# A change to a kernel

A Trainium2 kernel in raw Bass. Each change is traced through the code before it is run; then its result is given, and at the end why.

## The inputs

From the reference program:

~~~python
kernel_name = 'mk_vit_tower_d2_tok_img512_r4_47bc6d'
~~~

The reference program's inputs, by name, type and shape:

~~~text
x: float32 [128, 3, 176, 208]
L0_tok_W: float32 [128, 768]
L0_tok_b: float32 [128]
L0_tok_cls_token: float32 [1, 1, 128]
L0_tok_pos_emb: float32 [1, 144, 1]
L0_attn_ln_w: float32 [128]
L0_attn_ln_b: float32 [128]
L0_attn_in_proj_w: float32 [768, 128]
L0_attn_in_proj_b: float32 [768]
L0_attn_conv_w: float32 [256, 1, 4]
L0_attn_conv_b: float32 [256]
L0_attn_delta_w: float32 [256, 128]
L0_attn_delta_b: float32 [256]
L0_attn_state_mix: float32 [256]
L0_attn_skip_scale: float32 [256]
L0_attn_out_proj_w: float32 [128, 256]
L0_attn_out_proj_b: float32 [128]
L0_ffn_mr_w: float32 [3, 128, 128]
L0_ffn_mr_b: float32 [3, 128]
L0_ffn_mv_w: float32 [3, 128, 128]
L0_ffn_mv_b: float32 [3, 128]
L0_ffn_mv_alpha: float32 [3]
L0_ffn_gate_w: float32 [128, 8]
L0_ffn_gate_b: float32 [8]
L0_ffn_e_w1: float32 [8, 128, 512]
L0_ffn_e_b1: float32 [8, 512]
L0_ffn_e_w2: float32 [8, 512, 128]
L0_ffn_e_b2: float32 [8, 128]
L0_ffn_ln1_g: float32 [128]
L0_ffn_ln1_b: float32 [128]
L0_ffn_ln2_g: float32 [128]
L0_ffn_ln2_b: float32 [128]
L0_ffn_ln3_g: float32 [128]
L0_ffn_ln3_b: float32 [128]
L1_attn_w_qkv: float32 [128, 384]
L1_attn_b_qkv: float32 [384]
L1_attn_w_out: float32 [128, 128]
L1_attn_b_out: float32 [128]
L1_ffn_Wg: float32 [128, 16]
L1_ffn_bg: float32 [16]
L1_ffn_We: float32 [16, 128, 128]
L1_ffn_be: float32 [16, 128]
~~~

## The kernel

This version passes the check below. Parts that the changes do not touch are left out, as marked.

~~~python
from contextlib import ExitStack
import numpy as np
import concourse.bass as bass
from concourse import mybir
F32 = mybir.dt.float32
I32 = mybir.dt.int32
BF16 = mybir.dt.bfloat16
ALU = mybir.AluOpType
ACT = mybir.ActivationFunctionType
AX_X = mybir.AxisListType.X
D = 128
PATCH = 16
# ... lines 13 to 15 left out
NPATCH = GW * GH
S = NPATCH + 1
IMGS = 4
T = IMGS * S
T2 = T // 2
G = 96
NG = T // G
E = 8
FF = 512
FC = FF // 128
BLK = 256
BR = 4
CB = BLK // 128
HEADS = 8
HD = D // HEADS
QH = 4
WIN = 32
QB = 16
NQB = S // QB
KW = 128
STARTS = (0, S - KW)
NWIN = len(STARTS)
QK = 2 * WIN + QB
UB = 4
# ... lines 40 to 45 stand in the diff
for _name, _n in (("ln_w", 1), ("ln_b", 1), ("in_b", 8), ("conv_w", 8), ("conv_b", 2), ("state_mix", 2),
# ... lines 47 to 59 left out
def sizes(images):
    tokens = images * S
# ... lines 62 to 65 left out
def const_rows(images):
    tokens, region, blocks = sizes(images)
# ... lines 68 to 75 left out
    where, at = {}, 0
# ... lines 77 to 80 left out
def const_tiles():
    p = np.arange(128)
    band = np.full((128, NQB, QK), OUT, np.float32)
    for b in range(NQB):
        q = b * QB + np.arange(128) % QB
        key = first_key(b) + np.arange(QK)
        ok = abs(key[None, :] - q[:, None]) <= WIN
# ... lines 88 to 93 stand in the diff
        "before": (p[:, None] < p[None, :])[:, :G] - 1.0,
        "ones": np.ones((128, 128)),
        "head_rows": (p[:, None] // HD == np.arange(HEADS)[None, :]),
        "band": band.reshape(128, -1),
    }
    where, at = {}, 0
# ... lines 100 to 102 left out
    return where, np.concatenate([np.asarray(v, np.float32) for v in parts.values()], axis=1)
def build(nc, images, a):
    tokens, REGION, NB = sizes(images)
    ITERS = images // (2 * IMGS)
# ... lines 107 to 110 left out
    with ExitStack() as ctx:
        def sem(name):
            return ctx.enter_context(nc.semaphore(name))
        def sems(name):
# ... lines 115 to 122 stand in the diff
             for s in range(2)]
# ... lines 124 to 137 left out
        def C(name):
            o, n = cw[name]
            return cst[:, o:o + n]
        def R(name):
            o, n = rw[name]
            return crow[:, o:o + n]
        def V(name, k=0):
            o, n = COLS[name]
            return col[:, o + k:o + k + 1]
# ... lines 147 to 155 stand in the diff
        w_qkv, w_att, w_g = sb("w_qkv", [128, 3 * D]), sb("w_att", [128, D]), sb("w_g", [128, E2])
        q_neg, att_bias, shift3 = sb("q_neg", [128, 1]), sb("att_bias", [128, 1]), sb("shift3", [128, 1])
# ... lines 158 to 164 stand in the diff
        prep_pe = sem("prep_pe")
# ... lines 166 to 168 left out
        def first(n):
            return isinstance(n, int) and n == 0
        def hold(eng, s, value):
            eng.wait_ge(s, value)
            eng.sem_inc(held["pool" if eng is nc.gpsimd else "sync"], 1)
# ... lines 174 to 192 left out
        def pair(name, shape, dt=F32, where=None):
            return [sb(f"{name}{s}", shape, dt, where or mem_a) for s in range(2)]
# ... lines 195 to 200 left out
        acc = [[sb(f"acc{s}{c}", [128, T], F32, mem_a) for c in range(2)] for s in range(2)]
        h1, x2 = pair("h1", [128, T]), pair("x2", [128, T])
        x0, x1, pre, sqf, rf = (sb(name, [128, T], F32, mem_a) for name in ("x0", "x1", "pre", "sqf", "rf"))
# ... lines 204 to 213 stand in the diff
        slot_i = pair("slot_i", [G, 2 * NG], I32)
        PROJ, DELTA, DRIVE, GATE = (0, 3), (1, 4), (2, 5), (6, 7)
        x_landed = sems("x_landed")
# ... lines 217 to 221 left out
        conv, delta_ready, drive_ready = sems("conv"), sem("delta_ready"), sem("drive_ready")
        scanned, summed, gated = sem("scanned"), sems("summed"), sem("gated")
        out_done, h1_ready, h1_stored = sem("out_done"), sem("h1_ready"), sems("h1_stored")
# ... lines 225 to 230 left out
        logvar3, rstd3, x2_step, x2_stored = sem("logvar3"), sem("rstd3"), sem("x2_step"), sems("x2_stored")
# ... lines 232 to 239 stand in the diff
        def pooled_bank(bank):
# ... lines 241 to 251 left out
        def row_range(i, s):
            return bass.DynSlice((2 * i + s) * G, G)
# ... lines 254 to 256 left out
        class Item:
            def __init__(self, n, s):
                self.n, self.s = n, s
            def upto(self, per, k):
                return per * (2 * self.n + self.s) + k
            def old(self, k):
                return not isinstance(self.n, int) or 2 * self.n + self.s >= k
# ... lines 264 to 270 left out
        def a_sync(sp):
            for dst, src in ((cst, "cst"), (crow, "crow"), (col, "col"), (row, "row"), (w_tok, "w_tok"),
                             (w_in, "w_in"), (w_out, "w_out"), (w_mr, "w_mr"), (w_mv, "w_mv"), (w_gate, "w_gate")):
                src = a[src]
                if src.shape[0] == 1:
                    src = src.to_broadcast([128, src.shape[1]])
                sp.dma_start(dst[:], src).then_inc(loaded, 16)
# ... lines 278 to 280 left out
            def step(x, y, z, w):
                if x and x.more(2):
                    hold(sp, tok_done, x.upto(2, 2))
                    load(x.n + 1, x.s)
                if y:
                    hold(sp, h1_ready, y.upto(1, 1))
# ... lines 287 to 294 stand in the diff
            for s in range(2):
                sp.wait_ge(h1_stored[s], 16 * ITERS)
                sp.wait_ge(x2_stored[s], 16 * ITERS)
# ... lines 298 to 362 left out
            step(v.tensor_tensor(w_mr[:, 0, :], w_mr[:, 0, :], C("ident"), ALU.add))
# ... lines 364 to 393 left out
                last = nc.tensor.transpose(A0[:, 0, r * D:(r + 1) * D], w_mr[:, r, :], C("ident"))
# ... lines 395 to 445 left out
                nc.tensor.matmul(dst, C("before")[0:G, :], by_group(picks[z.s][:]), start=True, stop=False)
# ... lines 447 to 552 left out
        def a_scalar(act):
# ... lines 554 to 570 left out
            def step(x, y, z, w):
# ... lines 572 to 609 left out
                if y:
# ... lines 611 to 613 left out
                    nc.scalar.activation(two(rf[:]), both(A0), ACT.Ln, bias=eps_col[:, 0:1]).then_inc(logvar1, 1)
# ... lines 615 to 619 left out
                if z:
                    act.wait_ge(turned, z.upto(1, 1))
# ... lines 622 to 628 stand in the diff
                    unit_out(x, 2, B0)
                    unit_proj(x, 3, A1)
# ... lines 631 to 638 stand in the diff
                        act.wait_ge(pre_ready, y.upto(1, 0))
# ... lines 640 to 647 left out
                if z:
                    act.wait_ge(route_step, z.upto(ROUTE, 14))
                    nc.scalar.activation(wexp[z.s][:], wexp[z.s][:], ACT.Exp).then_inc(wexp_done, 1)
# ... lines 651 to 662 left out
        def a_vector(v):
# ... lines 664 to 698 left out
            def step(x, y, z, w):
# ... lines 700 to 742 left out
                if y:
# ... lines 744 to 747 left out
                    v.tensor_reduce(pool2[:], p2, AX_X, ALU.add).then_inc(pool_step, 1)
                if z:
                    route_first(v, z, A0)
                if y:
                    v.wait_ge(pool_step, y.upto(3, 2))
# ... lines 753 to 759 stand in the diff
                    route_mask(v, z)
# ... lines 761 to 767 stand in the diff
                    route_pairs(v, z)
# ... lines 769 to 795 left out
        def over_e(ap):
            return ap.unsqueeze(2).to_broadcast([G, NG, E])
        def route_after(v, z, k):
            v.wait_ge(route_step, z.upto(ROUTE, k))
        def route_first(v, z, bank):
            s = z.s
            v.wait_ge(turned, z.upto(1, 1))
            v.tensor_tensor(logit[s][:], logit_bank(bank).rearrange("p (g e) -> p g e", e=E),
                            RR("gate_b")[0:G, :].unsqueeze(1).to_broadcast([G, NG, E]), ALU.add
                            ).then_inc(route_step, 1)
            route_after(v, z, 1)
# ... lines 807 to 821 stand in the diff
            v.scalar_tensor_tensor(out=lmask[s][:], in0=pick1[s][:], scalar=-3e38, in1=logit[s][:],
                                   op0=ALU.mult, op1=ALU.add).then_inc(route_step, 1)
            route_after(v, z, 7)
            v.tensor_reduce(top2[s][:], lmask[s][:], AX_X, ALU.max).then_inc(route_step, 1)
            route_after(v, z, 8)
            v.tensor_tensor(cand[s][:], lmask[s][:], over_e(top2[s][:]), ALU.is_equal).then_inc(route_step, 1)
        def route_pairs(v, z):
            s = z.s
            route_after(v, z, 12)
            v.tensor_tensor(by_group(picks[s][:]), pick1[s][:], pick2[s][:], ALU.add).then_inc(route_step, 1)
            v.tensor_tensor(wexp[s][:], top2[s][:], top1[s][:], ALU.subtract).then_inc(route_step, 1)
            route_after(v, z, 13)
            v.tensor_tensor_scan(upto_g[s][:], within[:], picks[s][:], 0.0, ALU.mult, ALU.add).then_inc(route_step, 1)
        def route_ranks(v, z, bank):
# ... lines 836 to 838 left out
            if z.old(1):
                v.wait_ge(chosen_new, z.upto(1, 0))
            v.tensor_tensor(chosen[:], chosen[:], by_group(upto_g[s][:])[:, NG - 1, :], ALU.add).then_inc(chosen_new, 1)
            v.tensor_tensor(cand[s][:], rank_bank(bank), R("first")[0:G, :].unsqueeze(1).to_broadcast([G, NG, E]),
                            ALU.add).then_inc(route_step, 1)
            for choice, pick in ((0, pick1), (1, pick2)):
                route_after(v, z, 16 + 2 * choice)
                v.tensor_tensor(logit[s][:], cand[s][:], pick[s][:], ALU.mult).then_inc(route_step, 1)
                route_after(v, z, 17 + 2 * choice)
                v.tensor_reduce(slot[s][:, choice * NG:(choice + 1) * NG], logit[s][:], AX_X, ALU.add
                                ).then_inc(route_step, 1)
# ... lines 850 to 868 stand in the diff
                pool.wait_ge(unit_act, x.upto(8, DRIVE[c] + 1))
                pool.tensor_tensor(unit[x.s][DELTA[c]][:], unit[x.s][DELTA[c]][:], unit[x.s][DRIVE[c]][:], ALU.mult
                                   ).then_inc(drive_ready, 1)
            def step(x, y, z, w):
                if x:
# ... lines 874 to 882 left out
# ... lines 883 to 890 stand in the diff
                            pool.indirect_dma_start(
                                out=expert_in[:, :],
                                out_offset=bass.IndirectOffsetOnAxis(ap=slot_i[z.s][:, n:n + 1], axis=0),
                                in_=rows[z.s][:, g, :], in_offset=None).then_inc(scattered[z.s], 16)
            a_steps(pool, step)
            for s in range(2):
# ... lines 897 to 919 stand in the diff
        loaded_c, c_ready, bias_done = sem("loaded_c"), sem("c_ready"), sem("bias_done")
        in_turned, xt_ready, hid_done, hid_ready = (sems("in_turned"), sems("xt_ready"), sems("hid_done"),
                                                    sems("hid_ready"))
        y_done, rows_out_ready = sems("y_done"), sems("rows_out_ready")
        HK = 3
        TB = [P[s][0][:, 0, 0:BLK] for s in range(2)]
        YB = [P[s][0][:, 0, BLK:2 * BLK] for s in range(2)]
        HB = [[P[s][0][:, 1, 0:BLK], P[s][1][:, 0, 0:BLK], P[s][1][:, 1, 0:BLK]] for s in range(2)]
        GROUPS = NB // BR
        class Block:
            def __init__(self, i, q):
                self.n, self.q, self.s, self.k = BR * i + q, q, q % 2, (BR // 2) * i + q // 2
                self.i = i
            def first(self):
                return first(self.k)
        def following(b):
            return Block(b.i, b.q + 1) if b.q + 1 < BR else Block(b.i + 1, 0)
        def b_sync(sp):
            for dst, src in ((w_qkv, "w_qkv"), (w_att, "w_att"), (w_g, "w_g")):
                sp.dma_start(dst[:], a[src]).then_inc(loaded_c, 16)
            sp.wait_ge(tails_ready, 1)
            for e in range(E + 1):
                if e < E:
                    n = sp.value_load(tails[0:1, e:e + 1], min_val=0, max_val=tokens)
# ... lines 944 to 950 stand in the diff
            for s in range(2):
                sp.wait_ge(scattered[s], 16 * 2 * NG * ITERS)
# ... lines 953 to 958 stand in the diff
                             ).then_inc(r_landed[b.q], 16)
                if not first(b.i):
# ... lines 961 to 980 stand in the diff
            pe.wait_ge(slots_ready, LAST + 1)
            nc.tensor.matmul(YB[0][:, 0:E], C("ones")[0:G, :], chosen[:], start=True, stop=True).then_inc(count_done, 1)
# ... lines 983 to 991 stand in the diff
                    pe.wait_ge(w_landed[b.q], 16 * b.i + 16)
                    pe.wait_ge(xt_ready[b.s], b.k + 1)
                if c >= HK:
                    pe.wait_ge(hid_ready[b.s], FC * b.k + c + 1 - HK)
                nc.tensor.matmul(HB[b.s][c % HK], w_blk[b.q][:, c * 128:(c + 1) * 128], x_t[b.s][:], start=True, stop=True
                                 ).then_inc(hid_done[b.s], 1)
            def outputs(b):
                for t in range(CB):
                    for c in range(FC):
                        if t == 0:
                            pe.wait_ge(hid_ready[b.s], FC * b.k + c + 1)
                        last = nc.tensor.matmul(YB[b.s][:, t * 128:(t + 1) * 128],
# ... lines 1004 to 1041 left out
        def b_vector(v):
            n = [0]
            def chain(ins):
                n[0] += 1
# ... lines 1046 to 1051 stand in the diff
            v.tensor_copy(tails[:], count[0:1, :]).then_inc(tails_ready, 1)
            chain(v.tensor_tensor(over[:], count[:].unsqueeze(2).to_broadcast([128, E, KMAX]),
                                  R("kblk").unsqueeze(1).to_broadcast([128, E, KMAX]), ALU.is_gt))
# ... lines 1055 to 1067 left out
            v.tensor_scalar(table[:, NB:2 * NB], blk_e[:], float(E - 1), None, ALU.min).then_inc(table_ready, 1)
# ... lines 1069 to 1071 left out
            v.tensor_copy(shift3[:], TB[1][:, 1:2]).then_inc(c_ready, 1)
            v.tensor_copy(band[:], C("band"))
            v.tensor_copy(ident_h[:], C("ident"))
            v.tensor_reduce(parity[:], C("head_rows").rearrange("p (t j) -> p j t", j=2), AX_X, ALU.add)
            v.tensor_reduce(quad[:], C("head_rows").rearrange("p (t j) -> p j t", j=QH), AX_X, ALU.add)
            for j in range(2):
# ... lines 1078 to 1104 stand in the diff
            with v.Fori(1, GROUPS - 1) as i:
                for q in range(BR):
                    block(Block(i, q))
# ... lines 1108 to 1111 left out
        PH = 2 * HD
# ... lines 1113 to 1115 left out
        def pair_c(name, shape, dt=F32):
            return pair(name, shape, dt, mem_c)
        def one_c(name, shape, dt=F32):
            return sb(name, shape, dt, mem_c)
# ... lines 1120 to 1126 stand in the diff
        h2, h3, xm = one_c("h2", [128, 2 * T]), one_c("h3", [128, 2 * T]), one_c("xm", [128, T])
        xq, keys = one_c("xq", [128, IMGS, S]), one_c("keys", [128, IMGS, S])
        qs = one_c("qs", [128, T])
# ... lines 1130 to 1136 left out
        l16, c16, p16 = (one_c(name, [NI, E2]) for name in ("l16", "c16", "p16"))
        m16, b16, g16, gdiag = one_c("m16", [NI, 1]), one_c("b16", [NI, 1]), one_c("g16", [NI, 1]), one_c("gdiag", [NI, NI])
        pick_i, gate_bc = one_c("pick_i", [NI, 1], I32), one_c("gate_bc", [128, NI])
# ... lines 1140 to 1146 stand in the diff
        norm4_pe, norm4_act, xq_ready = sem("norm4_pe"), sem("norm4_act"), sem("xq_ready")
# ... lines 1148 to 1155 left out
        out_step, out_stored = sem("out_step"), sems("out_stored")
# ... lines 1157 to 1163 stand in the diff
        def stripe(j):
# ... lines 1165 to 1177 left out
        def in_window(qb):
            at = first_key(qb) - STARTS[window(qb)]
# ... lines 1180 to 1185 left out
        class Single:
            def __init__(self, t):
                self.t = t
            def upto(self, per, k):
                return per * self.t + k
            def old(self, k):
                return not isinstance(self.t, int) or self.t >= k
# ... lines 1193 to 1199 left out
        def c_steps(eng, step):
            def still(t):
                step(*[Item((t - k) // 2, (t - k) % 2) if 0 <= t - k <= LAST else None for k in range(C_LAG + 1)])
# ... lines 1203 to 1208 stand in the diff
                sp.dma_start(h1c[x.s][:], h1_dram[:, a_range(x.n, x.s)]).then_inc(h_landed[x.s], 16)
                if x.old(2):
# ... lines 1211 to 1216 stand in the diff
                    hold(sp, last_done, x.upto(1, 0))
                    hold(sp, out_step, x.upto(IMGS + 1, -1))
# ... lines 1219 to 1222 left out
            def store(x):
                hold(sp, out_step, x.upto(IMGS + 1, IMGS + 1))
                sp.dma_start(a["out"][:, a_range(x.n, x.s)], outs[x.s][:]).then_inc(out_stored[x.s], 16)
            def step(v, w, x, y, z):
# ... lines 1227 to 1230 left out
                if z:
                    store(z)
            c_steps(sp, step)
# ... lines 1234 to 1266 stand in the diff
            pe.wait_ge(c_ready, 2)
            for s in range(2):
                pe.wait_ge(rows_out_ready[s], NB // 2)
            def project(bank, w, src):
                for g in range(2):
                    last = nc.tensor.matmul(bank[:, g, 0:T2], w, two(src)[:, g, :], start=True, stop=True)
                return last
            def centre(bank, x, src):
                for g in range(2):
                    last = nc.tensor.matmul(bank[:, g, 0:T2], C("center"), src[:, x.half(g)], start=True, stop=True)
                return last
            def moe(x, bank):
                pe.wait_ge(nrows_ready, x.upto(1, 1))
                for g in range(NG):
                    last = nc.tensor.transpose(bank[:, g // 3, (g % 3) * G:(g % 3 + 1) * G], nrows[:, g, :],
                                               C("ident")[0:G, 0:G])
                last.then_inc(moe_done, 1)
            def query_or_key(x, k, bank):
                for g in range(2):
                    last = nc.tensor.matmul(bank[:, g, 0:T2].rearrange("p (m n) -> p m n", m=2),
# ... lines 1287 to 1289 left out
            def values_in(x, r, bank):
                for w in range(UB):
                    m, j = (r * UB + w) // NWIN, (r * UB + w) % NWIN
                    last = nc.tensor.matmul(bank[0:KW, 0, w * D:(w + 1) * D],
# ... lines 1294 to 1296 left out
            def scores(x, u):
# ... lines 1298 to 1303 left out
                for b, (m, qb) in enumerate(blocks(u)):
                    for t in range(HEADS // QH):
                        at = slice(t * QH * HD, (t + 1) * QH * HD)
# ... lines 1307 to 1315 left out
                ends = mask(slice(0, UB), 0, QK // QB, QK // QB - 1)
# ... lines 1317 to 1322 left out
                    done = nc.tensor.transpose(XB[0:KW, b * 128:(b + 1) * 128], ex[u][:, b, :], C("ident"))
                done.then_inc(ext_done, 1)
            def values(x, u):
# ... lines 1326 to 1331 left out
                for j in range(2):
                    for t in range(NT):
                        at = slice(t * PH, (t + 1) * PH)
# ... lines 1335 to 1338 left out
                while b < UB:
# ... lines 1340 to 1343 left out
                    for t in range(NT):
                        at = slice(t * PH, (t + 1) * PH)
# ... lines 1346 to 1452 left out
        def c_scalar(act):
# ... lines 1454 to 1509 left out
            def step(v, w, x, y, z):
# ... lines 1511 to 1555 left out
                if w:
                    inverse_root(w, r4, A0, norm4_pe, norm4_act)
                if x:
# ... lines 1559 to 1575 stand in the diff
                    v.wait_ge(scores_done, x.upto(NU, 0))
                for j in range(QH):
                    last = v.tensor_scalar(stripe(j), qs[:].rearrange("p (n q) -> p n q", q=QB), quad[:, j:j + 1], None,
                                           ALU.mult)
                last.then_inc(qdiag_ready, 1)
# ... lines 1581 to 1599 left out
            def row_halves(x):
                v.wait_ge(ysum_step, x.upto(YSUM, YSUM))
                for g in range(NG):
                    last = v.bn_stats(halves3[:, g, :], ysum[:, g, :])
                last.then_inc(halves3_ready, 1)
            def row_stats(x):
# ... lines 1606 to 1608 left out
                for g in range(NG):
                    last = v.bn_aggr(stats[:, g, :], halves3[:, g, :])
# ... lines 1611 to 1617 left out
            def residual(x):
                v.wait_ge(out_step, x.upto(IMGS + 1, IMGS))
                v.tensor_tensor(outs[x.s][:], outs[x.s][:], h3[:, x.s * T:(x.s + 1) * T], ALU.add).then_inc(out_step, 1)
            def last_layer(x, bank):
# ... lines 1622 to 1625 left out
                for m in range(IMGS):
                    v.tensor_scalar(four(outs[x.s][:])[:, m, :], bank[:, m // 2, (m % 2) * S:(m % 2 + 1) * S],
# ... lines 1628 to 1635 stand in the diff
                    minimum(y, 8)
# ... lines 1637 to 1730 left out
        def pick_gate(v, x):
            v.wait_ge(pick_exp, x.upto(1, 1))
            v.reciprocal(g16[:], g16[:]).then_inc(pick_step, 1)
            v.wait_ge(pick_step, x.upto(PICK, 8))
            v.tensor_scalar(gdiag[:], C("ident")[0:NI, 0:NI], g16[:, 0:1], None, ALU.mult).then_inc(pick_step, 1)
# ... lines 1736 to 1741 left out
            c_sync(sp)
# ... lines 1743 to 1748 stand in the diff
            a_scalar(act)
# ... lines 1750 to 1761 left out
def kernel(**inputs):
# ... lines 1763 to 1790 left out
    row = np.concatenate([rparts[k].reshape(1, n) for k, (_, n) in ROWS.items()], axis=1)
    w_exp = np.concatenate([
        f["L0_ffn_e_w1"],
# ... lines 1794 to 1799 stand in the diff
        "x": x, "w_tok": w_tok, "w_in": order_w.transpose(2, 0, 1),
# ... lines 1801 to 1815 left out
~~~

## The check

Each version is built for the chip and then run in the instruction-level simulator with its race detector on. The run must end, and the outputs must be finite and agree with the reference within bounds. A version can fail by a data race, a semaphore race, a deadlock, NaN or inf, wrong values, a read of memory that it has not written, or a refusal by the build. The simulator fills memory that was never written with NaN and refuses most reads of bytes that still belong to an earlier tile.

## Change 1, to the kernel above

~~~diff
--- before.py
+++ after.py
@@ -40,6 +40,8 @@
 NU = IMGS * NQB // UB
 NV = IMGS * NWIN // UB
 E2 = 16
+RW = D + 4
+TOKEN, FIRST, W0, W1 = D, D + 1, D + 2, D + 3
 EPS = 1e-5
 OUT = 1e30
 COLS = {}
@@ -88,6 +90,8 @@
         band[:, b, :][ok] = 0.0
     band = np.concatenate([band, band[:, :UB - 1]], axis=1)
     parts = {
+        "token": p[:, None] * NG + np.arange(NG)[None, :],
+        "dump": p[:, None] * CB + np.arange(CB)[None, :],
         "center": np.eye(128) - 1.0 / D,
         "mean": np.full((128, 128), 1.0 / D),
         "ident": np.eye(128),
@@ -115,8 +119,8 @@
             return [sem(f"{name}{s}") for s in range(2)]
         def sb(name, shape, dt=F32, where=ctx):
             return where.enter_context(nc.sbuf_tensor(name, shape, dt))
-        expert_in = nc.dram_tensor("expert_in", (E * REGION + BLK, D), F32, kind="Internal").ap()
-        expert_out = nc.dram_tensor("expert_out", (NB * BLK, D), F32, kind="Internal").ap()
+        expert_in = nc.dram_tensor("expert_in", (E * REGION + BLK, RW), F32, kind="Internal").ap()
+        expert_out = nc.dram_tensor("expert_out", (3 * tokens + BLK, D), F32, kind="Internal").ap()
         h1_dram = nc.dram_tensor("h1_dram", (128, tokens), F32, kind="Internal").ap()
         x2_dram = nc.dram_tensor("x2_dram", (images // IMGS * G, NG * D), F32, kind="Internal").ap()
         P = [[ctx.enter_context(nc.psum_tensor(f"psum{s}{k}", [128, 2, 512], F32)) for k in range(2)]
@@ -147,9 +151,6 @@
         def RR(name):
             o, n = ROWS[name]
             return row[:, o:o + n]
-        slots = sb("slots", [G, ITERS * 4 * NG])
-        weights = sb("weights", [G, ITERS * 4 * NG])
-        out_rows = sb("out_rows", [G, ITERS * 4 * NG])
         chosen = sb("chosen", [G, E])
         table = sb("table", [1, 2 * NB], I32)
         tails = sb("tails", [1, E], I32)
@@ -158,7 +159,6 @@
         band, ident_h = sb("band", [128, cw["band"][1]], BF16), sb("ident_h", [128, 128], BF16)
         parity, pair_ones = sb("parity", [128, 2]), sb("pair_ones", [KW, 2, 2 * HD])
         quad = sb("quad", [128, QH])
-        place = [sb(f"place{s}", [G, 2 * NG], I32) for s in range(2)]
         loaded = sem("loaded")
         prep = sem("prep")
         prep_act = sem("prep_act")
@@ -204,10 +204,10 @@
         view = [sb(f"view{k}", [128, T], F32, mem_a) for k in range(3)]
         pooled, pooled_ready = sb("pooled", [128, T // 2], F32, mem_a), sem("pooled_ready")
         pool2, pool4 = sb("pool2", [128, T // 2], F32, mem_a), sb("pool4", [128, T // 4], F32, mem_a)
-        rows = pair("rows", [G, NG, D])
+        rows = pair("rows", [G, NG, RW])
         logit, lmask, cand = pair("logit", [G, NG, E]), pair("lmask", [G, NG, E]), pair("cand", [G, NG, E])
         pick1, pick2, picks = pair("pick1", [G, NG, E]), pair("pick2", [G, NG, E]), pair("picks", [G, E * NG])
-        top1, top2, best = pair("top1", [G, NG]), pair("top2", [G, NG]), pair("best", [G, NG])
+        top1, top2, best2 = pair("top1", [G, NG]), pair("top2", [G, NG]), pair("best2", [G, NG])
         wexp, wsum = pair("wexp", [G, NG]), pair("wsum", [G, NG])
         upto_g, within = pair("upto_g", [G, E * NG]), sb("within", [G, E * NG], F32, mem_a)
         slot = pair("slot", [G, 2 * NG])
@@ -232,8 +232,8 @@
         turned, rows_ready, route_step = sem("turned"), sem("rows_ready"), sem("route_step")
         wexp_done, rank_done, slots_ready, scattered = (sem("wexp_done"), sem("rank_done"), sem("slots_ready"),
                                                         sems("scattered"))
-        chosen_new = sem("chosen_new")
-        ROUTE = 23
+        chosen_new, token_ready = sem("chosen_new"), sem("token_ready")
+        ROUTE = 22
         A0, A1, B0, B1 = P[0][0], P[0][1], P[1][0], P[1][1]
         def both(bank):
             return bank[:, :, 0:T2]
@@ -287,8 +287,8 @@
                     sp.dma_start(h1_dram[:, a_range(y.n, y.s)], h1[y.s][:]).then_inc(h1_stored[y.s], 16)
                 if z:
                     hold(sp, rows_ready, z.upto(2, 2))
-                    sp.dma_start(x2_dram[row_range(z.n, z.s), :], rows[z.s][:].rearrange("p g d -> p (g d)")
-                                 ).then_inc(x2_stored[z.s], 16)
+                    sp.dma_start(x2_dram[row_range(z.n, z.s), :].rearrange("p (g d) -> p g d", d=D),
+                                 rows[z.s][:, :, 0:D]).then_inc(x2_stored[z.s], 16)
             for s in range(2):
                 load(0, s)
             a_steps(sp, step)
@@ -622,7 +622,8 @@
                     if z.old(2):
                         act.wait_ge(scattered[z.s], 16 * 2 * NG * z.n)
                         act.wait_ge(x2_stored[z.s], 16 * z.n)
-                    nc.scalar.activation(rows[z.s][:, 0:4, :].rearrange("p g d -> p (g d)"), A0[0:G, 0, 0:4 * 128],
+                    nc.scalar.activation(rows[z.s][:, 0:4, 0:D],
+                                         A0[0:G, 0, 0:4 * 128].rearrange("p (g d) -> p g d", d=D),
                                          ACT.Copy).then_inc(rows_ready, 1)
                 if x:
                     unit_out(x, 1, A1)
@@ -631,8 +632,9 @@
                     unit_out(x, 3, A1)
                 if z:
                     act.wait_ge(route_step, z.upto(ROUTE, 1))
-                    nc.scalar.activation(rows[z.s][:, 4:NG, :].rearrange("p g d -> p (g d)"),
-                                         A0[0:G, 1, 0:(NG - 4) * 128], ACT.Copy).then_inc(rows_ready, 1)
+                    nc.scalar.activation(rows[z.s][:, 4:NG, 0:D],
+                                         A0[0:G, 1, 0:(NG - 4) * 128].rearrange("p (g d) -> p g d", d=D),
+                                         ACT.Copy).then_inc(rows_ready, 1)
                 if y:
                     act.wait_ge(mr_done, y.upto(1, 1))
                     if y.old(1):
@@ -753,7 +755,9 @@
                     p4 = pool2[:].rearrange("p (n k) -> p n k", k=2)
                     v.tensor_tensor(pool4[:], p4[:, :, 0], p4[:, :, 1], ALU.add).then_inc(pool_step, 1)
                 if z:
-                    route_best(v, z, logit, pick1, 3)
+                    if z.old(2):
+                        v.wait_ge(scattered[z.s], 16 * 2 * NG * z.n)
+                    route_best(v, z, logit, pick1, 3, rows[z.s][:, :, FIRST])
                 if x:
                     silu(x, 0)
                 if z:
@@ -761,7 +765,7 @@
                 if x:
                     delta(x, 0)
                 if z:
-                    route_best(v, z, lmask, pick2, 9)
+                    route_best(v, z, lmask, pick2, 9, best2[z.s][:])
                 if x:
                     last_tap(x, 0)
                 if z:
@@ -807,15 +811,15 @@
             v.tensor_reduce(top1[s][:], logit[s][:], AX_X, ALU.max).then_inc(route_step, 1)
             route_after(v, z, 2)
             v.tensor_tensor(cand[s][:], logit[s][:], over_e(top1[s][:]), ALU.is_equal).then_inc(route_step, 1)
-        def route_best(v, z, src, pick, k):
+        def route_best(v, z, src, pick, k, best):
             s = z.s
             rev = R("rev")[0:G, :].unsqueeze(1).to_broadcast([G, NG, E])
             route_after(v, z, k)
             v.tensor_tensor(cand[s][:], cand[s][:], rev, ALU.mult).then_inc(route_step, 1)
             route_after(v, z, k + 1)
-            v.tensor_reduce(best[s][:], cand[s][:], AX_X, ALU.max).then_inc(route_step, 1)
+            v.tensor_reduce(best, cand[s][:], AX_X, ALU.max).then_inc(route_step, 1)
             route_after(v, z, k + 2)
-            v.tensor_tensor(pick[s][:], cand[s][:], over_e(best[s][:]), ALU.is_equal).then_inc(route_step, 1)
+            v.tensor_tensor(pick[s][:], cand[s][:], over_e(best), ALU.is_equal).then_inc(route_step, 1)
         def route_mask(v, z):
             s = z.s
             route_after(v, z, 6)
@@ -850,19 +854,13 @@
         def route_slots(v, z):
             s = z.s
             route_after(v, z, 20)
-            v.tensor_copy(slots[:, bass.DynSlice(z.n * 4 * NG + s * 2 * NG, 2 * NG)], slot[s][:]
-                          ).then_inc(route_step, 1)
-            if z.old(2):
-                v.wait_ge(scattered[s], 16 * 2 * NG * z.n)
             v.tensor_copy(slot_i[s][:], slot[s][:]).then_inc(slots_ready, 1)
         def route_weights(v, z):
             s = z.s
-            def at(choice):
-                return weights[:, bass.DynSlice(z.n * 4 * NG + s * 2 * NG + choice * NG, NG)]
             v.wait_ge(wexp_done, z.upto(2, 2))
-            v.reciprocal(at(0), wsum[s][:]).then_inc(route_step, 1)
-            route_after(v, z, 22)
-            v.tensor_tensor(at(1), wexp[s][:], at(0), ALU.mult).then_inc(route_step, 1)
+            v.reciprocal(rows[s][:, :, W0], wsum[s][:]).then_inc(route_step, 1)
+            route_after(v, z, 21)
+            v.tensor_tensor(rows[s][:, :, W1], wexp[s][:], rows[s][:, :, W0], ALU.mult).then_inc(route_step, 1)
         def a_pool(pool):
             def drive(x, c):
                 pool.wait_ge(delta_ready, x.upto(2, c + 1))
@@ -883,8 +881,14 @@
                     pool.tensor_tensor(acc[x.s][0][:], acc[x.s][0][:], unit[x.s][DRIVE[0]][:], ALU.add
                                        ).then_inc(summed[0], 1)
                 if z:
+                    if z.old(2):
+                        pool.wait_ge(scattered[z.s], 16 * 2 * NG * z.n)
+                    pool.tensor_scalar(rows[z.s][:, :, TOKEN], C("token")[0:G, :], float((2 * z.n + z.s) * T), None,
+                                       ALU.add).then_inc(token_ready, 1)
+                    hold(pool, token_ready, z.upto(1, 1))
                     hold(pool, rows_ready, z.upto(2, 2))
                     hold(pool, slots_ready, z.upto(1, 1))
+                    hold(pool, route_step, z.upto(ROUTE, ROUTE))
                     for choice in range(2):
                         for g in range(NG):
                             n = choice * NG + g
@@ -897,23 +901,25 @@
                 pool.wait_ge(scattered[s], 16 * 2 * NG * ITERS)
         mem_a.close()
         mem_b = ExitStack()
-        WCOLS = FF + FC * D + FC + D
+        WCOLS = FF + FC * D + FC + D + 1
         w_blk = [sb(f"w_blk{q}", [128, WCOLS], F32, mem_b) for q in range(BR)]
-        rows_in = [sb(f"rows_in{q}", [128, CB, D], F32, mem_b) for q in range(BR)]
+        rows_in = [sb(f"rows_in{q}", [128, CB, RW], F32, mem_b) for q in range(BR)]
+        share0, share1, share = (pair(n, [128, CB], F32, mem_b) for n in ("share0", "share1", "share"))
+        second, dest = pair("second", [128, CB], F32, mem_b), pair("dest", [128, CB], I32, mem_b)
+        sums_y = pair("sums_y", [128, CB, D], F32, mem_b)
         rows_out = pair("rows_out", [128, CB, D], F32, mem_b)
         x_t = pair("x_t", [128, BLK], F32, mem_b)
         hid = pair("hid", [128, FC, BLK], F32, mem_b)
-        zeros = sb("zeros", [128, CB * D], F32, mem_b)
+        zeros = sb("zeros", [128, CB, RW], F32, mem_b)
         count = sb("count", [128, E], F32, mem_b)
         nblk, ends, ones_e = (sb("nblk", [128, E], F32, mem_b), sb("ends", [128, E], F32, mem_b),
                               sb("ones_e", [128, E], F32, mem_b))
         over = sb("over", [128, E, KMAX], F32, mem_b)
         past = sb("past", [1, NB, E], F32, mem_b)
         blk_e, blk_done = sb("blk_e", [1, NB], F32, mem_b), sb("blk_done", [1, NB], F32, mem_b)
-        shift = sb("shift", [128, E], F32, mem_b)
-        moved = sb("moved", [G, ITERS * 4 * NG], F32, mem_b)
         count_done, table_step, table_ready = sem("count_done"), sem("table_step"), sem("table_ready")
-        out_rows_step, zero_filled, tails_ready = sem("out_rows_step"), sem("zero_filled"), sem("tails_ready")
+        zero_filled, tails_ready = sem("zero_filled"), sem("tails_ready")
+        share_step, dest_ready, sums_ready = sems("share_step"), sems("dest_ready"), sems("sums_ready")
         w_landed = [sem(f"w_landed{q}") for q in range(BR)]
         r_landed = [sem(f"r_landed{q}") for q in range(BR)]
         block_stored = sems("block_stored")
@@ -944,7 +950,8 @@
                     at = bass.DynSlice(n + e * REGION, BLK)
                 else:
                     at = slice(E * REGION, E * REGION + BLK)
-                sp.dma_start(expert_in[at, :].rearrange("(p c) d -> p (c d)", c=CB), zeros[:]
+                sp.dma_start(expert_in[at, :].rearrange("(p c) d -> p (c d)", c=CB),
+                             zeros[:].rearrange("p c d -> p (c d)")
                              ).then_inc(zero_filled, 16)
             sp.wait_ge(zero_filled, 16 * (E + 1))
             sp.wait_ge(table_ready, 1)
@@ -953,6 +960,7 @@
             def load(b):
                 if not first(b.i):
                     hold(sp, in_turned[b.s], b.k - BR // 2 + 1)
+                    hold(sp, dest_ready[b.s], b.k - BR // 2 + 1)
                 r = sp.value_load(table[0:1, bass.DynSlice(b.n, 1)], min_val=0, max_val=E * REGION)
                 sp.dma_start(rows_in[b.q][:].rearrange("p c d -> p (c d)"),
                              expert_in[bass.DynSlice(r, BLK), :].rearrange("(p c) d -> p (c d)", c=CB)
@@ -961,20 +969,22 @@
                     hold(sp, rows_out_ready[b.s], b.k - BR // 2 + 1)
                 e = sp.value_load(table[0:1, bass.DynSlice(NB + b.n, 1)], min_val=0, max_val=E - 1)
                 sp.dma_start(w_blk[b.q][:], a["w_exp"][bass.DynSlice(e * 128, 128), :]).then_inc(w_landed[b.q], 16)
-            def store(b):
-                hold(sp, rows_out_ready[b.s], b.k + 1)
-                sp.dma_start(expert_out[bass.DynSlice(b.n * BLK, BLK), :].rearrange("(p c) d -> p (c d)", c=CB),
-                             rows_out[b.s][:].rearrange("p c d -> p (c d)")).then_inc(block_stored[b.s], 16)
             for q in range(BR):
                 load(Block(0, q))
             with sp.Fori(1, GROUPS) as i:
                 for q in range(BR):
-                    store(Block(i - 1, q))
                     load(Block(i, q))
-            for q in range(BR):
-                store(Block(GROUPS - 1, q))
-            for s in range(2):
-                sp.wait_ge(block_stored[s], 16 * (NB // 2))
+        def b_pool(pool):
+            def store(b):
+                hold(pool, dest_ready[b.s], b.k + 1)
+                hold(pool, rows_out_ready[b.s], b.k + 1)
+                for c in range(CB):
+                    pool.indirect_dma_start(
+                        out=expert_out[:, :], out_offset=bass.IndirectOffsetOnAxis(ap=dest[b.s][:, c:c + 1], axis=0),
+                        in_=rows_out[b.s][:, c, :], in_offset=None).then_inc(block_stored[b.s], 16)
+            with pool.Fori(0, GROUPS) as i:
+                for q in range(BR):
+                    store(Block(i, q))
         def b_tensor(pe):
             pe.wait_ge(chosen_new, 2 * ITERS)
             pe.wait_ge(rows_ready, 2 * (LAST + 1))
@@ -983,9 +993,9 @@
             def turn_in(b):
                 pe.wait_ge(r_landed[b.q], 16 * b.i + 16)
                 if not b.first():
-                    pe.wait_ge(rows_out_ready[b.s], b.k)
+                    pe.wait_ge(sums_ready[b.s], b.k)
                 for c in range(CB):
-                    last = nc.tensor.transpose(TB[b.s][:, c * 128:(c + 1) * 128], rows_in[b.q][:, c, :], C("ident"))
+                    last = nc.tensor.transpose(TB[b.s][:, c * 128:(c + 1) * 128], rows_in[b.q][:, c, 0:D], C("ident"))
                 last.then_inc(in_turned[b.s], 1)
             def hidden(b, c):
                 if c == 0:
@@ -1046,6 +1056,7 @@
                 ins.then_inc(table_step, 1)
                 v.wait_ge(table_step, n[0])
             chain(v.memset(zeros[:], 0.0))
+            chain(v.tensor_scalar(zeros[:, :, TOKEN], C("dump"), float(2 * tokens), None, ALU.add))
             chain(v.memset(ones_e[:], 1.0))
             v.wait_ge(count_done, 1)
             chain(v.tensor_copy(count[:], YB[0][:, 0:E]))
@@ -1078,27 +1089,40 @@
                 v.memset(pair_ones[:, j, j * HD:(j + 1) * HD], 1.0)
                 v.memset(pair_ones[:, j, (1 - j) * HD:(2 - j) * HD], 0.0)
             v.tensor_scalar(q_neg[:], V("q_b"), -float(HD) ** -0.5, None, ALU.mult).then_inc(c_ready, 1)
-            chain(v.tensor_tensor(shift[:], ends[:], nblk[:], ALU.subtract))
-            chain(v.tensor_scalar(shift[:], shift[:], float(BLK), None, ALU.mult))
-            chain(v.tensor_tensor(shift[:], shift[:], R("first"), ALU.subtract))
-            chain(v.tensor_tensor(over[:, 1:E, 0], shift[:, 1:E], shift[:, 0:E - 1], ALU.subtract))
-            chain(v.tensor_scalar(out_rows[:], slots[:], shift[0:G, 0:1], None, ALU.add))
-            for e in range(1, E):
-                chain(v.tensor_scalar(moved[:], slots[:], float(e * REGION), over[0:G, e:e + 1, 0], ALU.is_ge, ALU.mult))
-                chain(v.tensor_tensor(out_rows[:], out_rows[:], moved[:], ALU.add))
-            v.sem_inc(out_rows_step, 1)
             def take_in(b):
                 v.wait_ge(in_turned[b.s], b.k + 1)
                 v.tensor_copy(x_t[b.s][:], TB[b.s]).then_inc(xt_ready[b.s], 1)
+            def shares(b):
+                expert = w_blk[b.q][:, WCOLS - 1:WCOLS]
+                first_pick = rows_in[b.q][:, :, FIRST]
+                v.wait_ge(r_landed[b.q], 16 * b.i + 16)
+                v.wait_ge(w_landed[b.q], 16 * b.i + 16)
+                v.tensor_scalar(second[b.s][:], first_pick, expert, float(tokens), ALU.not_equal, ALU.mult
+                                ).then_inc(share_step[b.s], 1)
+                v.scalar_tensor_tensor(out=share0[b.s][:], in0=first_pick, scalar=expert, in1=rows_in[b.q][:, :, W0],
+                                       op0=ALU.is_equal, op1=ALU.mult).then_inc(share_step[b.s], 1)
+                v.scalar_tensor_tensor(out=share1[b.s][:], in0=first_pick, scalar=expert, in1=rows_in[b.q][:, :, W1],
+                                       op0=ALU.not_equal, op1=ALU.mult).then_inc(share_step[b.s], 1)
+                if not b.first():
+                    v.wait_ge(block_stored[b.s], 16 * CB * b.k)
+                v.wait_ge(share_step[b.s], 4 * b.k + 3)
+                v.tensor_tensor(share[b.s][:], share0[b.s][:], share1[b.s][:], ALU.add).then_inc(share_step[b.s], 1)
+                v.tensor_tensor(dest[b.s][:], rows_in[b.q][:, :, TOKEN], second[b.s][:], ALU.add
+                                ).then_inc(dest_ready[b.s], 1)
             def block(b, final=False):
                 if not final:
                     take_in(following(b))
+                shares(b)
                 v.wait_ge(y_done[b.s], b.k + 1)
-                if not b.first():
-                    v.wait_ge(block_stored[b.s], 16 * b.k)
-                v.tensor_tensor(rows_out[b.s][:], YB[b.s].rearrange("p (c d) -> p c d", c=CB),
-                                w_blk[b.q][:, WCOLS - D:WCOLS].unsqueeze(1).to_broadcast([128, CB, D]), ALU.add
-                                ).then_inc(rows_out_ready[b.s], 1)
+                v.tensor_tensor(sums_y[b.s][:], YB[b.s].rearrange("p (c d) -> p c d", c=CB),
+                                w_blk[b.q][:, WCOLS - 1 - D:WCOLS - 1].unsqueeze(1).to_broadcast([128, CB, D]), ALU.add
+                                ).then_inc(sums_ready[b.s], 1)
+                v.wait_ge(share_step[b.s], 4 * b.k + 4)
+                v.wait_ge(sums_ready[b.s], b.k + 1)
+                for c in range(CB):
+                    last = v.tensor_scalar(rows_out[b.s][:, c, :], sums_y[b.s][:, c, :], share[b.s][:, c:c + 1], None,
+                                           ALU.mult)
+                last.then_inc(rows_out_ready[b.s], 1)
             take_in(Block(0, 0))
             for q in range(BR):
                 block(Block(0, q))
@@ -1120,7 +1144,7 @@
         def ring_c(name, shape, dt=F32):
             return [sb(f"{name}{k}", shape, dt, mem_c) for k in range(RING)]
         h1c, x2c = pair_c("h1c", [128, T]), pair_c("x2c", [G, NG, D])
-        ycho, ysum = pair_c("ycho", [G, 2 * NG, D]), one_c("ysum", [G, NG, D])
+        ycho, ysum = pair_c("ycho", [G, 2, NG, D]), one_c("ysum", [G, NG, D])
         halves3, stats = one_c("halves3", [G, NG, 6]), one_c("stats", [G, NG, 2])
         root3, move3, nrows = one_c("root3", [G, NG]), one_c("move3", [G, NG]), one_c("nrows", [G, NG, D])
         sq4, r4, sq5, r5 = (one_c(name, [128, T]) for name in ("sq4", "r4", "sq5", "r5"))
@@ -1140,7 +1164,7 @@
         wsel, outs = one_c("wsel", [128, IMGS, D + 1]), pair_c("outs", [128, T])
         h_landed, gathered = sems("h_landed"), sems("gathered")
         x2_landed = sems("x2_landed")
-        place_ready, ysum_step, moe_done = sem("place_ready"), sem("ysum_step"), sem("moe_done")
+        ysum_step, moe_done = sem("ysum_step"), sem("moe_done")
         halves3_ready, stats_ready, root_step, moved_ready = (sem("halves3_ready"), sem("stats_ready"), sem("root_step"),
                                                               sem("moved_ready"))
         nrows_ready, h2_ready = sem("nrows_ready"), sem("h2_ready")
@@ -1157,7 +1181,7 @@
         zeroed = sem("zeroed")
         HEAD = 3
         PICK = 9
-        YSUM = 3
+        YSUM = 2
         C_LAG = 4
         C_LEAD = 6
         S0, S1, XB, VB = P[1][0][:, 0, :], P[1][0][:, 1, :], P[1][1][:, 0, :], P[1][1][:, 1, :]
@@ -1203,6 +1227,8 @@
             for t in range(LAST + C_LAG + 1):
                 still(t)
         def c_sync(sp):
+            for s in range(2):
+                sp.wait_ge(block_stored[s], 16 * CB * (NB // 2))
             def load(x):
                 if x.old(2):
                     hold(sp, h2_ready, x.upto(1, -1))
@@ -1211,6 +1237,10 @@
                     hold(sp, ysum_step, x.upto(YSUM, -YSUM))
                 sp.dma_start(x2c[x.s][:].rearrange("p g d -> p (g d)"), x2_dram[row_range(x.n, x.s), :]
                              ).then_inc(x2_landed[x.s], 16)
+                for choice in range(2):
+                    sp.dma_start(ycho[x.s][:, choice, :, :].rearrange("p g d -> p (g d)"),
+                                 expert_out[choice * tokens + (2 * x.n + x.s) * T:choice * tokens + (2 * x.n + x.s + 1) * T,
+                                            :].rearrange("(p g) d -> p (g d)", g=NG)).then_inc(gathered[x.s], 16)
             def experts(x):
                 hold(sp, pick_step, x.upto(PICK, 6))
                 if x.old(1):
@@ -1234,33 +1264,16 @@
             for s in range(2):
                 sp.wait_ge(out_stored[s], 16 * ITERS)
         def c_pool(pool):
-            for s in range(2):
-                pool.wait_ge(block_stored[s], 16 * (NB // 2))
-            pool.wait_ge(c_ready, 2)
-            def gather(x):
-                hold(pool, place_ready, x.upto(1, 1))
-                if x.old(2):
-                    hold(pool, ysum_step, x.upto(YSUM, -YSUM))
-                for k in range(2 * NG):
-                    pool.indirect_dma_start(
-                        out=ycho[x.s][:, k, :], out_offset=None, in_=expert_out[:, :],
-                        in_offset=bass.IndirectOffsetOnAxis(ap=place[x.s][:, k:k + 1], axis=0)
-                    ).then_inc(gathered[x.s], 16)
             def weighted_sum(x):
-                pool.wait_ge(gathered[x.s], 16 * 2 * NG * (x.n + 1))
-                w = weights[:, bass.DynSlice(x.n * 4 * NG + x.s * 2 * NG, 2 * NG)]
-                pool.tensor_tensor(ycho[x.s][:], ycho[x.s][:], w.unsqueeze(2).to_broadcast([G, 2 * NG, D]), ALU.mult
-                                   ).then_inc(ysum_step, 1)
+                pool.wait_ge(gathered[x.s], 32 * (x.n + 1))
                 pool.wait_ge(x2_landed[x.s], 16 * x.n + 16)
+                pool.tensor_tensor(x2c[x.s][:], x2c[x.s][:], ycho[x.s][:, 0, :, :], ALU.add).then_inc(ysum_step, 1)
                 pool.wait_ge(ysum_step, x.upto(YSUM, 1))
-                pool.tensor_tensor(x2c[x.s][:], x2c[x.s][:], ycho[x.s][:, 0:NG, :], ALU.add).then_inc(ysum_step, 1)
-                pool.wait_ge(ysum_step, x.upto(YSUM, 2))
                 if x.old(1):
                     pool.wait_ge(nrows_ready, x.upto(1, 0))
-                pool.tensor_tensor(ysum[:], x2c[x.s][:], ycho[x.s][:, NG:, :], ALU.add).then_inc(ysum_step, 1)
+                pool.tensor_tensor(ysum[:], x2c[x.s][:], ycho[x.s][:, 1, :, :], ALU.add).then_inc(ysum_step, 1)
             def step(v, w, x, y, z):
                 if v:
-                    gather(v)
                     weighted_sum(v)
             c_steps(pool, step)
         def c_tensor(pe):
@@ -1559,17 +1572,11 @@
                     exps(x, 7)
             c_steps(act, step)
         def c_vector(v):
-            v.wait_ge(out_rows_step, 1)
             for s in range(2):
-                v.wait_ge(block_stored[s], 16 * (NB // 2))
+                v.wait_ge(block_stored[s], 16 * CB * (NB // 2))
             for u in range(NU):
                 last = v.memset(ex[u][:], 0.0)
             last.then_inc(zeroed, 1)
-            def row_numbers(x):
-                if x.old(2):
-                    v.wait_ge(gathered[x.s], 16 * 2 * NG * x.n)
-                v.tensor_copy(place[x.s][:], out_rows[:, bass.DynSlice(x.n * 4 * NG + x.s * 2 * NG, 2 * NG)]
-                              ).then_inc(place_ready, 1)
             def queries(x):
                 v.wait_ge(q_ready, x.upto(1, 1))
                 if x.old(1):
@@ -1628,8 +1635,6 @@
                                     wsel[:, m, D:D + 1], gate_bc[:, m:m + 1], ALU.add, ALU.mult
                                     ).then_inc(out_step, 1)
             def step(v_, w, x, y, z):
-                if v_:
-                    row_numbers(v_)
                 if y:
                     halves(y, 5)
                     heads(y, 5)
@@ -1743,6 +1748,7 @@
         @block.gpsimd
         def _(pool):
             a_pool(pool)
+            b_pool(pool)
             c_pool(pool)
         @block.scalar
         def _(act):
@@ -1794,6 +1800,7 @@
         f["L0_ffn_e_w2"].reshape(E, FC, 128, D).transpose(0, 2, 1, 3).reshape(E, 128, FC * D),
         f["L0_ffn_e_b1"].reshape(E, FC, 128).transpose(0, 2, 1),
         np.broadcast_to(f["L0_ffn_e_b2"][:, None, :], (E, 128, D)),
+        np.broadcast_to(np.arange(E, 0, -1, dtype=np.float32)[:, None, None], (E, 128, 1)),
     ], axis=2).reshape(E * 128, -1)
     w_last = np.concatenate([f["L1_ffn_We"], f["L1_ffn_be"][:, :, None]], axis=2).reshape(E2 * 128, D + 1)
     arrays = {
~~~

### Trace

1. The diff, hunk by hunk.
   - Constants: `RW = D + 4`, so a row carries TOKEN, FIRST, W0 and W1. New const tiles are "token" `[128, NG]` and "dump" `[128, CB]`.
   - DRAM: `expert_in` gets 132 columns; `expert_out` becomes `3 * tokens + BLK` rows.
   - Removed: `slots`, `weights`, `out_rows`, `place`, `shift`, `moved`, `out_rows_step`, `place_ready`. `best` becomes `best2`; ROUTE goes 23 to 22; `token_ready` is added.
   - Phase A: strided copies into `rows`; FIRST is written by `route_best`, W0 and W1 by `route_weights`, TOKEN by the pool; the scatter gains two holds.
   - Phase B: `w_blk` gets one more column (expert code); new tiles are `share*`, `second`, `dest`, `sums_y`; `zeros` carries dump numbers; the store moves to a pool loop of indirect scatters; `turn_in` waits on `sums_ready`.
   - Phase C: two plain loads fill `ycho` on `gathered`; the gather and the weighting go; YSUM goes 3 to 2.

2. Does ROUTE = 22 count right? `route_first` gives 1 to 3, the first `route_best` 4 to 6, mask 7 to 9, the second `route_best` 10 to 12, pairs and scan 13 to 15. Ranks give 16, then 17 to 20. The `slots` copy (21) is gone, so `reciprocal` is 21, `route_after(v, z, 21)` waits on it, and the product is 22. `hold(pool, route_step, z.upto(ROUTE, ROUTE))` for item 0 is 22, for item 1 is 44. Counts and waits agree.

3. Are all 132 columns written before the scatter? Scalar writes 0:D (`rows_ready`, 2 per item). Vector writes FIRST (step 5), W0 (21) and W1 (22). Pool writes TOKEN, held by `token_ready` at `upto(1,1)`. Every writer has a hold before `indirect_dma_start`.

4. Can these writes overtake the scatter of the item two before, in the same slot? Vector waits `scattered[z.s]` at `16 * 2 * NG * z.n` before the first `route_best`, and pool waits the same before TOKEN. For n = 1 in slot 0 that is the full count of item 0, and item 2's scatter comes after both. The wait removed from `route_slots` is covered by this earlier one on the same engine, so `slot_i` is safe too. The x2 store reads only `0:D`, which scalar alone rewrites behind `x2_stored`.

5. Is `float((2 * z.n + z.s) * T)` legal? It needs a Python int. The body of `a_steps` is left out. The printed `c_steps` unrolls with `for t in range(LAST + C_LAG + 1)`, so the integer slices of `expert_out` in `load` build. Nothing printed shows a register loop in phase A. No failure follows from the printed lines.

6. Is "token" in memory when the pool first reads `cst`? The first z comes after x steps in which pool waited on `delta_ready` and `unit_act`, from engines working behind the loads. Their `loaded` waits are left out, but the dependency path exists.

7. Does the expert code match FIRST? FIRST is the maximum of `cand * rev`; the code column is `np.arange(E, 0, -1)`. The values of "rev" are left out. `pick` tests `cand == best` with non-candidates at 0, so `rev` must be positive and distinct, which agrees with 8..1.

8. Destinations. A first pick has `second = 0`, so `dest = TOKEN`; a second pick has `dest = TOKEN + tokens`. Together these cover rows 0 to 2*tokens - 1 once each. A padding row has FIRST = 0, never equal to 1..8, so `dest = 2*tokens + j + tokens` with j in 0..255. The last is `3*tokens + 255`, the final row of `expert_out`. In bounds, and phase C reads only rows below `2*tokens`.

9. Phase B waits. `share_step[s]` rises 4 per block: wait 4k+3, one increment, wait 4k+4. For k = 0 that is 3 and 4, for k = 1 it is 7 and 8. `block_stored` gets 2*16 per block; `16 * CB * b.k` is 32 for k = 1, reachable only when both scatters of k = 0 have landed. That wait precedes writes of `share`, `dest`, `sums_y` and `rows_out`.
   `second` is rewritten earlier, but its old reader is an older vector instruction, and the vector has since waited on `sums_ready` of a later one. ScalarE and VectorE queues are strict FIFO.

10. Buffer reuse in `load`: for k = 2, `in_turned` and `dest_ready` must reach 1, so `rows_in[q]` has had its last reader; `w_blk[q]` waits `rows_out_ready` 1, later than both `sums_y` and the share reads. `turn_in` of block k waits `sums_ready` k, which is the only vector read of YB for block k-1, so the PSUM bank is free.

11. A cycle? `shares(b)` waits on the store of b-2, which pool issues after `rows_out_ready` of b-2, already passed by vector. SP loads of group i wait only on blocks of group i-1. Final block: no `take_in`. None closes.

12. Memory reuse: `zeros` moves up about 2.4 KiB in `mem_b`, and its memset has no wait in front in `b_vector`. What lay there in `mem_a` is in left-out lines; those offsets near 37 KiB come well before the `rows` tiles. Space shrinks in the persistent set (at least 288 bytes), and phase B is far smaller than A.

13. Do stores collide? Padding in block b and block b+1, and all spare blocks, name the same dump rows, `3*tokens + j`. Consecutive blocks use different slots, and nothing makes store b+1 wait for store b. The Trainium skill's DMA page says two DMAs on one queue are not ordered. Within one DMA the rows are distinct. The written data is `share = 0` times a finite value, and no instruction reads those rows. So the overlap cannot change a result; it could only be reported by a detector that resolves runtime scatter rows and treats the one pool queue as unordered. The phase A scatters also leave many writes to `expert_in[:, :]` in flight, so a detector going by the whole operand without queue order would have to reject those too.

14. Phase C. `gathered` is 32 per item per slot; wait `32 * (x.n + 1)`. `ycho` reload holds `ysum_step` at `upto(2, -2)`: for item 2 that is 2, both sums of item 0. Pool waits step 1 before reading `x2c`. `c_sync` waits `16 * CB * (NB // 2)` first, so `expert_out` has landed and `mem_b` is finished. The pool's removed `block_stored` wait comes through `gathered`.

15. Operands: `tensor_scalar` with a `[128,1]` pointer and an immediate, and int32 `dest` below 2^24, are legal; all inputs start at partition 0.

16. Weighing: counts, bounds and lifetimes close. The riskiest access is the repeated dump rows across neighbouring stores, which no wait orders; the value side closes because phase C reads only `choice * tokens + ...`. The forecast is a pass, with a DRAM race report as the main alternative.

Verdict before the run: it passes the check (chance of passing: 64 in 100).

### Result

The version failed with a data race.

~~~text
RaceCondition: Single-core race (core 0)
WRITE(expert_out) without proper synchronization with prior op WRITE(expert_out) that updates block_stored1 to 1168, but this WRITE only waited on block_stored1 >= 1152. Both are SDMA packets (numbered per (queue, engine) ring, over the whole run, in the order their producers registered them): prior is packet #530 on SWDGE queue 0 (qPoolDynamic) engine 10; current is packet #532 on SWDGE queue 0 (qPoolDynamic) engine 9: different SDMA engines of one queue, and nothing but a waited semaphore orders packets across engines. Remedy: wait the earlier DMA's semaphore before issuing the later one, or [cut]
Prior Instruction I-5305 :  PL DMACopy out=[dt.float32@expert_out_set:[[128, 55552], [1, 128]]] in=[dt.float32@rows_out1_set:[[256, 128], [1, 128]], dt.int32@dest1_set:[[2, 128], [1, 1]], R[Pool_last_index_5303]] queue=qPoolDynamic mode=Copy oob_is_err=True cce_op=AluOpType.bypass single_packet=False ant_dge_precooked=False  update:S[block_stored1]+=16
Current Instruction I-5317 :  PL DMACopy out=[dt.float32@expert_out_set:[[128, 55552], [1, 128]]] in=[dt.float32@rows_out0_set:[[256, 128], [1, 128]], dt.int32@dest0_set:[[2, 128], [1, 1]], R[Pool_last_index_5315]] queue=qPoolDynamic mode=Copy oob_is_err=True cce_op=AluOpType.bypass single_packet=False ant_dge_precooked=False  update:S[block_stored0]+=16
~~~

## Trying a fix

Step 13 found this: `block_stored1` 1168 is 16 * 73, `c = 0` of slot 1, k = 36, block 73; the later write is block 74's in slot 0. `dest_ready` carries only 1152 = 32 * 36. The pool must wait for each store; spare blocks repeat dump rows too.

~~~diff
--- before.py
+++ after.py
@@ -983,4 +983,5 @@
                         out=expert_out[:, :], out_offset=bass.IndirectOffsetOnAxis(ap=dest[b.s][:, c:c + 1], axis=0),
                         in_=rows_out[b.s][:, c, :], in_offset=None).then_inc(block_stored[b.s], 16)
+                hold(pool, block_stored[b.s], 16 * CB * (b.k + 1))
             with pool.Fori(0, GROUPS) as i:
                 for q in range(BR):
~~~

After both scatters of a block the slot's count is exactly 32 * (k + 1), so the new hold passes only when they have landed, and the next block's scatters follow it. Within a block the dump rows differ. The DMAs need nothing further from another engine, so no cycle appears, and no memory is added. The remaining risk is a fault in phase B or C that this race hid, perhaps in lines left out. Chance of passing: 80 in 100.

The patched version passed the check.

The run confirms that waiting for each block's full count removes the reported race; the patched version was not run on a chip. It cures the fault but adds more order than needed. "The pool must wait for each store" is too strong: only stores that can share dump rows need order, and full blocks lose their overlap too. Which blocks hold padding is known only at run time, so a wait written in the loop covers every store. A hold on the other slot, after the next block's `dest_ready` and `rows_out_ready` holds, would also serve; it orders the same stores and only places the wait later. "Spare blocks" rests on left-out table lines.

## Why change 1 failed

The Trainium skill's DMA page gives the rule: a queue does not order a later DMA's write after an earlier DMA's write, and only a waited completion semaphore does. Before the change each block stored to its own `b.n * BLK` rows, so neighbours needed no order. On a chip the unpatched writes are unordered too, but each carries share 0 and phase C reads only rows below `2*tokens`; only the checker objects.

The trace in hindsight. Step 13 found the collision and the missing wait, then let it go. It reasoned that a detector going by the whole operand would also reject phase A's scatters. That argues against only one kind of detector: phase A's scatters address distinct slots for real picks, so a detector that resolves the runtime rows accepts them and still rejects the dump rows. Step 13 had cited the rule that a queue does not order DMAs and then weighed harm to the output, although the check fails on a data race whether or not the bytes are read. Step 16 repeated this by closing "the value side".

Step 9 showed the only ordering, `block_stored[b.s]` of the same slot. Setting it beside `store(b)` would have shown that no wait reaches the neighbour's store in the other slot; the patched version supplies one. The deciding counts in steps 2, 9 and 14 hold.

To carry over. When indirect DMA stores send unused rows to a shared dump area, check that every two stores in flight name different rows or are separated by a completion wait; a wait that covers only the slot's own earlier store leaves the neighbouring block's store in the other slot unordered, and unread bytes still count as a race for the checker.
